# Four residual graph layers: GAT, max-aggregating GraphSAGE, GAT, mean-aggregating convolution

A Trainium2 kernel in raw Bass, and a series of changes to it. Each change is traced through the code, then its result is given.

Each engine runs its own program over the batches, and one batch passes through two GAT layers on heads `LA` and `LB`, a GraphSAGE layer with a neighbour maximum, a third GAT layer `LC`, and a mean-aggregating layer. TensorE does transposes, projections and the attention sums into `ps`; VectorE builds the weights in `Pbuf`, normalises the sums and picks neighbours eight keys at a time; ScalarE does the casts, exponentials and normalisations. GpSimd gathers neighbour rows from the DRAM `table`, and SP issues the loads, the row broadcasts and the store of `X`. Large buffers such as `WHbuf`, `xcbuf`, `Pbuf` and the PSUM banks are reused by several stages. Counting semaphores order all of it: each wait names the total that the producer has reached by that batch, tile or head, with seeds added before the loops where a double buffer starts out free.

## The inputs

The reference program's inputs, by name, type and shape:

~~~text
x: float32 [8, 2048, 128]
adj: int32 [8, 2048, 2048]
L0_gnn_W1: float32 [8, 128, 32]
L0_gnn_a1: float32 [8, 64]
L0_gnn_W2: float32 [256, 128]
L0_gnn_a2: float32 [256]
L1_gnn_W_self: float32 [128, 128]
L1_gnn_b_self: float32 [128]
L1_gnn_W_neigh: float32 [128, 128]
L1_gnn_b_neigh: float32 [128]
L1_gnn_gamma: float32 [128]
L1_gnn_beta: float32 [128]
L2_gnn_W: float32 [128, 128]
L2_gnn_a: float32 [64, 1]
L3_gnn_W: float32 [128, 128]
L3_gnn_B: float32 [128, 128]
~~~

## The kernel

This version passes the check below.

~~~python
from contextlib import ExitStack
import concourse.bass as bass
from concourse import mybir
ALU = mybir.AluOpType
ACT = mybir.ActivationFunctionType
AX = mybir.AxisListType.X
F32, BF16, F16 = mybir.dt.float32, mybir.dt.bfloat16, mybir.dt.float16
U8, U32, I32 = mybir.dt.uint8, mybir.dt.uint32, mybir.dt.int32
P = 128
EPS = 1e-5
SLOPE = 0.2
SLOPE3 = 0.1
GQ, GD = 56.0, 14.0
KEYS = 8
HALF = KEYS // 2
LOADS = 14
class Layer:
    def __init__(self, name, H, D, KB):
        self.name, self.H, self.D, self.KB = name, H, D, KB
        self.C = D + 1
        self.per_bank = 3 if D > 32 else 8
def build(nc, x, adj, W1, a1, W2, a2, Wself, bself, Wneigh, bneigh, gamma, beta, WC, aC, W3, B3, out):
    B, N, F = x.shape
    T = N // P
    LA = Layer("gat_heads", W1.shape[0], W1.shape[2], 1)
    LB = Layer("gat_out", 1, F, W1.shape[0] * W1.shape[2] // P)
    LC = Layer("gat_mid", 4, WC.shape[1] // 4, 1)
    HIDDEN = LA.H * LA.D
    KW = N + KEYS
    SP3 = 3 * F + 2
    with ExitStack() as ctx:
        def sb(name, shape, dt=F32):
            return ctx.enter_context(nc.sbuf_tensor(name, shape, dt))
        def sem(name):
            return ctx.enter_context(nc.semaphore(name))
        A = sb("A", [P, T, N], BF16)
        AT = sb("AT", [P, T, N], U8)
        X = sb("X", [P, T, F])
        Hn = sb("Hn", [P, T, F])
        Agg = sb("Agg", [P, T, F])
        WHbuf = sb("WHbuf", [P, T * LA.H * LA.C])
        xcbuf = sb("xcbuf", [P, T * HIDDEN])
        Pbuf = sb("Pbuf", [P, 2, N])
        Rb = sb("Rb", [P, 2, N])
        hT = sb("hT", [P, 2, 2, P])
        iota = sb("iota", [P, N], F16)
        ident = sb("ident", [P, P])
        identb = sb("identb", [P, P], BF16)
        offdiag = sb("offdiag", [P, P], BF16)
        ones = sb("ones", [P, P])
        before = sb("before", [T, T + 1])
        selfidx = sb("selfidx", [P, T])
        tmpi = sb("tmpi", [P, T], I32)
        shiftq = sb("shiftq", [P, 1])
        shiftd = sb("shiftd", [P, 1])
        eps = sb("eps", [P, 1])
        zero_row = sb("zero_row", [1, F])
        Wf = {}
        for L in (LA, LB, LC):
            Wf[L] = dict(cat=sb(L.name + "_cat", [P, L.KB, L.H * L.D + L.H]),
                         f1=sb(L.name + "_f1", [P, L.KB, L.H]), f2=sb(L.name + "_f2", [P, L.KB, L.H]))
        Wsn = sb("Wsn", [P, 2, F])
        W3s = sb("W3s", [P, 2, F])
        rowsb = sb("rowsb", [P, 4, F])
        deg = sb("deg", [P, T])
        lone = sb("lone", [P, T])
        selfkey = sb("selfkey", [P, T])
        aii = sb("aii", [P, T])
        small = sb("small", [P, 5, T])
        pooled = sb("pooled", [P, 2, F])
        count = sb("count", [P, 2, 1])
        stats = sb("stats", [P, T, 6])
        f2c = sb("f2c", [P, T, 8])
        q = sb("q", [P, T, 8])
        d = sb("d", [P, T, 8])
        hsum = sb("hsum", [P, LA.H * LA.C])
        hpart = sb("hpart", [P, LA.H * LA.C])
        cmax = sb("cmax", [8, 1])
        cdiag = sb("cdiag", [8, 8])
        cb = sb("cb", [P, 8])
        rden = sb("rden", [P, T])
        mdeg = sb("mdeg", [T, 2])
        mdegi = sb("mdegi", [T, 2], I32)
        cumf = sb("cumf", [1, T + 1])
        cum = sb("cum", [1, T + 1], I32)
        base = sb("base", [1, 1])
        keys8 = sb("keys8", [P, KEYS])
        idx = sb("idx", [P, KEYS], U32)
        stage_i32 = Rb[:, :, :].bitcast(I32)
        f1row, f2row = Pbuf[0:8, 0, :], Pbuf[0:8, 1, :]
        xc = xcbuf[:, :].rearrange("p (t c) -> p t c", t=T)
        Dg = xcbuf[:, 0:T * F // 2].bitcast(BF16).rearrange("p (t c) -> p t c", t=T)
        key = xcbuf[:, 0:KW // 2].bitcast(F16)
        G = xcbuf[:, KW // 2:KW // 2 + 2 * (HALF + 1) * F].rearrange("p (s f) -> p s f", f=F)
        PS3 = WHbuf[:, 0:T * SP3 // 2].bitcast(BF16).rearrange("p (t c) -> p t c", t=T)
        Aflat = Agg[:, :, :].rearrange("p t f -> p (t f)")
        Zs = Aflat[:, 0:T * LA.C]
        Es = Aflat[:, T * LA.C:T * (LA.C + LA.D)]
        Pflat = Pbuf[:, :, :].rearrange("p u n -> p (u n)")
        rest = Pbuf[:, 0, :].rearrange("p (t f) -> p t f", t=T)
        def WH(L):
            return WHbuf[:, 0:T * L.H * L.C].rearrange("p (t h c) -> p t h c", t=T, h=L.H)
        ps = ctx.enter_context(nc.psum_tensor("ps", [P, 8, 512], F32))
        psb = ps[:, :, :].rearrange("p b c -> p (b c)").bitcast(BF16).rearrange("p (b c) -> p b c", b=4)
        table = nc.dram_tensor("table", [N + 1, F], F32, kind="Internal").ap()
        rrows = nc.dram_tensor("rrows", [3, 8, N], F32, kind="Internal").ap()
        w_in = sem("w_in")
        w_fold = sem("w_fold")
        cchain = sem("cchain")
        consts = sem("consts")
        ready = sem("ready")
        settled = sem("settled")
        zero_in = sem("zero_in")
        x_in = sem("x_in")
        adj_in = [sem("adj_in0"), sem("adj_in1")]
        cast_done = sem("cast_done")
        at_ps = sem("at_ps")
        at_done = sem("at_done")
        dg_done = sem("dg_done")
        deg_ps = sem("deg_ps")
        cum_ps = sem("cum_ps")
        lv = sem("lv")
        ln = [dict(root=sem(f"ln{k}_root"), st=sem(f"ln{k}_stats"), v=sem(f"ln{k}_chain"), h=sem(f"ln{k}_done")) for k in range(5)]
        S = {L: {k: sem(f"{L.name}_{k}") for k in (
            "T",
            "hT",
            "W",
            "ev",
            "row",
            "v",
            "hs",
            "hsc",
            "cb",
            "exp",
            "rst",
            "rin0", "rin1",
            "p",
            "pe",
            "e",
            "pv",
        )} for L in (LA, LB, LC)}
        tab_in = sem("tab_in")
        keyed = sem("keyed")
        key_pad = sem("key_pad")
        found = sem("found")
        idx_ready = [sem("idx_ready0"), sem("idx_ready1")]
        got = [[sem(f"got{h * HALF + s}") for s in range(HALF)] for h in range(2)]
        reduced = sem("reduced")
        cleared = sem("cleared")
        M = {m: {k: sem(f"{m}_{k}") for k in ("T", "hT", "W", "ev", "y")} for m in ("sage", "pool")}
        part = sem("part")
        rest_done = sem("rest_done")
        ones3 = sem("ones3")
        pool_ps = sem("pool_ps")
        pool_v = sem("pool_v")
        x_done = sem("x_done")
        out_done = sem("out_done")
        LN_CHAIN, PREP_CHAIN, LV_CHAIN, POOL_CHAIN = 7, 8, 11, 4
        POST = {LA: 7, LB: 9, LC: 5}
        ACC_READ = 2
        MINNED = {LA: 5, LB: 6}
        P0 = {LA: 2 * T, LB: 0, LC: 2 * T}
        def plain(eng):
            eng.wait_ge(ready, 1)
        def settle(eng):
            eng.sem_inc(settled, 1)
        class Chain:
            def __init__(self, eng, s, start, total):
                self.eng, self.s, self.start, self.total, self.n = eng, s, start, total, 0
            def __call__(self, ins):
                self.n += 1
                ins.then_inc(self.s, 1)
                plain(self.eng)
                self.eng.wait_ge(self.s, self.start + self.n)
            def end(self):
                assert self.n == self.total, (self.n, self.total)
        block = ctx.enter_context(nc.Block())
        @block.sync
        def _(sp):
            loads = (
                (Wf[LA]["cat"][:, 0, 0:HIDDEN].rearrange("p (h d) -> p h d", h=LA.H), W1.rearrange("h f d -> f h d")),
                (Wf[LB]["cat"][:, :, 0:F], W2.rearrange("(k p) c -> p k c", p=P)),
                (Wf[LC]["cat"][:, 0, 0:F], WC),
                (Wsn[:, 0, :], Wself), (Wsn[:, 1, :], Wneigh), (W3s[:, 0, :], B3), (W3s[:, 1, :], W3),
                (rowsb[:, 0, :], bself.partition_broadcast(P)), (rowsb[:, 1, :], bneigh.partition_broadcast(P)),
                (rowsb[:, 2, :], gamma.partition_broadcast(P)), (rowsb[:, 3, :], beta.partition_broadcast(P)),
                (Pbuf[:, 0, 0:2 * HIDDEN], a1.rearrange("h d -> (h d)").partition_broadcast(P)),
                (Pbuf[:, 1, 0:2 * F], a2.partition_broadcast(P)),
                (Pbuf[:, 1, 512:512 + 2 * LC.D], aC.rearrange("d o -> (d o)").partition_broadcast(P)),
            )
            assert len(loads) == LOADS
            for dst, src in loads:
                sp.dma_start(dst, src).then_inc(w_in, 16)
            sp.wait_ge(ready, 1)
            sp.dma_start(table[0:1, :], zero_row[:, :]).then_inc(zero_in, 16)
            sp.wait_ge(zero_in, 16)
            with sp.Fori(0, B) as b:
                plain(sp)
                sp.wait_ge(out_done, b * 16)
                settle(sp)
                with sp.Fori(0, T // 2) as tt:
                    for u in range(2):
                        rows = x[bass.ds(b, 1), bass.ds(tt * (2 * P) + u * P, P), :].rearrange("o p f -> (o p) f")
                        sp.dma_start(X[:, bass.ds(tt * 2 + u, 1), :].rearrange("p o f -> p (o f)"), rows).then_inc(x_in, 16)
                        plain(sp)
                        sp.wait_ge(cast_done, b * T + tt * 2 + (u + 1))
                        src = adj[bass.ds(b, 1), bass.ds(tt * (2 * P) + u * P, P), :].rearrange("o p n -> (o p) n")
                        sp.dma_start(stage_i32[:, u, :], src).then_inc(adj_in[u], 16)
                for li, L in enumerate((LA, LB, LC)):
                    s = S[L]
                    if L is LC:
                        plain(sp)
                        sp.wait_ge(ln[1]["h"], (b + 1) * T)
                        sp.dma_start(table[1:N + 1, :].rearrange("(t p) f -> p t f", p=P), Hn[:, :, :]).then_inc(tab_in, 16)
                    plain(sp)
                    sp.wait_ge(s["exp"], (b + 1) * 3)
                    sp.dma_start(rrows[li, 0:L.H, :], f1row[0:L.H, :]).then_inc(s["rst"], 16)
                    plain(sp)
                    sp.wait_ge(s["rst"], b * 16 + 16)
                    settle(sp)
                    if L.H == 1:
                        sp.dma_start(Rb[:, 0, :], rrows[li, 0, :].partition_broadcast(P)).then_inc(s["rin0"], 16)
                    else:
                        with sp.Fori(0, L.H // 2) as hh:
                            for u in range(2):
                                plain(sp)
                                sp.wait_ge(s["p"], (b * L.H + hh * 2 + (u + 1)) * T)
                                src = rrows[li, bass.ds(hh * 2 + u, 1), :].rearrange("o n -> (o n)")
                                sp.dma_start(Rb[:, u, :], src.partition_broadcast(P)).then_inc(s[f"rin{u}"], 16)
                plain(sp)
                sp.wait_ge(x_done, b + 1)
                sp.dma_start(out[bass.ds(b, 1)].rearrange("o (t p) f -> p (o t) f", p=P), X[:, :, :]).then_inc(out_done, 16)
            sp.wait_ge(out_done, B * 16)
        @block.gpsimd
        def _(pool):
            built = [0]
            def c(ins):
                built[0] += 1
                ins.then_inc(cchain, 1)
                pool.wait_ge(cchain, built[0])
            c(pool.memset(ones[:, :], 1.0))
            c(pool.memset(shiftq[:, :], GQ))
            c(pool.memset(shiftd[:, :], GD))
            c(pool.memset(eps[:, :], EPS))
            c(pool.memset(zero_row[:, :], 0.0))
            c(pool.memset(base[:, :], 0.0))
            c(pool.affine_select(out=ident[:, :], in_=ones[:, :], compare_op=ALU.is_equal, fill=0.0, base=0,
                                 pattern=[[-1, P]], channel_multiplier=1))
            c(pool.affine_select(out=before[:, :], in_=ones[0:T, 0:T + 1], compare_op=ALU.is_gt, fill=0.0, base=0,
                                 pattern=[[1, T + 1]], channel_multiplier=-1))
            c(pool.tensor_copy(identb[:, :], ident[:, :]))
            c(pool.affine_select(out=offdiag[:, :], in_=ones[:, :], compare_op=ALU.not_equal, fill=0.0, base=0,
                                 pattern=[[-1, P]], channel_multiplier=1))
            numbers = Rb[:, 0, :].bitcast(I32)
            c(pool.iota(numbers, [[1, N]], base=1, channel_multiplier=0))
            c(pool.tensor_copy(iota[:, :], numbers))
            c(pool.iota(tmpi[:, :], [[P, T]], base=1, channel_multiplier=1))
            pool.tensor_copy(selfidx[:, :], tmpi[:, :]).then_inc(consts, 1)
            with pool.Fori(0, B) as b:
                plain(pool)
                pool.wait_ge(tab_in, b * 16 + 16)
                plain(pool)
                pool.wait_ge(lv, (b + 1) * LV_CHAIN)
                settle(pool)
                first = pool.value_load(cum[0:1, 0:1], min_val=0, max_val=1 << 20)
                last = pool.value_load(cum[0:1, T:T + 1], min_val=0, max_val=1 << 20)
                with pool.Fori(first, last) as r:
                    for half in range(2):
                        plain(pool)
                        pool.wait_ge(idx_ready[half], r + 1)
                        settle(pool)
                        for s in range(HALF):
                            k = half * HALF + s
                            pool.indirect_dma_start(
                                out=G[:, k + half + 1, :], out_offset=None, in_=table,
                                in_offset=bass.IndirectOffsetOnAxis(ap=idx[:, k:k + 1], axis=0)).then_inc(got[half][s], 16)
        @block.scalar
        def _(act):
            def norm(k, b, src, dst, func):
                plain(act)
                act.wait_ge(ln[k]["v"], b * LN_CHAIN + 5)
                act.activation(small[:, 4, :], small[:, 4, :], ACT.Sqrt, bias=eps[:, 0:1], scale=1.0 / F).then_inc(ln[k]["root"], 1)
                plain(act)
                act.wait_ge(ln[k]["v"], (b + 1) * LN_CHAIN)
                with act.Fori(0, T) as t:
                    act.activation(dst[:, bass.ds(t, 1), :], src[:, bass.ds(t, 1), :], func,
                                   bias=small[:, 1, bass.ds(t, 1)], scale=small[:, 0, bass.ds(t, 1)]).then_inc(ln[k]["h"], 1)
            def prepare(L, b):
                s = S[L]
                with act.Fori(0, T // 2) as tt:
                    for u in range(2):
                        n = b * T + tt * 2 + u
                        plain(act)
                        act.wait_ge(s["T"], n + 1)
                        act.wait_ge(s["W"], n + 1)
                        act.activation(hT[:, u, 0:L.KB, :], ps[:, u, 0:L.KB * P].rearrange("p (k c) -> p k c", k=L.KB),
                                       ACT.Copy).then_inc(s["hT"], 1)
                    for u in range(2):
                        n = b * T + tt * 2 + u
                        plain(act)
                        act.wait_ge(s["W"], n + 3)
                        for k, row in enumerate((f1row, f2row)):
                            act.activation(row[0:L.H, bass.ds(tt * (2 * P) + u * P, P)],
                                           ps[0:L.H, 4 + u, k * P:(k + 1) * P], ACT.Copy).then_inc(s["row"], 1)
                plain(act)
                act.wait_ge(s["hs"], b + 1)
                act.activation(hsum[:, 0:L.H * L.C], ps[:, 6, 0:L.H * L.C], ACT.Copy).then_inc(s["hsc"], 1)
                plain(act)
                act.wait_ge(s["v"], b * PREP_CHAIN + 7)
                act.activation(q[:, :, 0:L.H], f2c[:, :, 0:L.H], ACT.Exp, bias=shiftq[:, 0:1], scale=1 - SLOPE).then_inc(s["exp"], 1)
                act.activation(d[:, :, 0:L.H], f2c[:, :, 0:L.H], ACT.Exp, bias=shiftd[:, 0:1], scale=SLOPE).then_inc(s["exp"], 1)
                act.activation(f1row[0:L.H, :], f2row[0:L.H, :], ACT.Exp, bias=shiftq[0:L.H, 0:1], scale=1.0).then_inc(s["exp"], 1)
            def elu_exp(L, n):
                plain(act)
                act.wait_ge(S[L]["pv"], n * POST[L] + MINNED[L] + 2 * POST[L])
                E = Es if L is LA else xcbuf[:, 0:T * L.D]
                act.activation(E, E, ACT.Exp).then_inc(S[L]["e"], 1)
            def operands(m, b, results):
                with act.Fori(0, T // 2) as tt:
                    for u in range(2):
                        n = b * T + tt * 2 + u
                        plain(act)
                        act.wait_ge(M[m]["T"], n + 1)
                        act.wait_ge(M[m]["W"], n + 1)
                        act.activation(hT[:, u, :, :], ps[:, u, 0:2 * P].rearrange("p (k c) -> p k c", k=2),
                                       ACT.Copy).then_inc(M[m]["hT"], 1)
                    if results:
                        for u in range(2):
                            plain(act)
                            act.wait_ge(M[m]["W"], b * T + tt * 2 + (u + 3))
                            act.activation(Agg[:, bass.ds(tt * 2 + u, 1), :],
                                           ps[:, 2 + u, 0:F].rearrange("p (o f) -> p o f", o=1), ACT.Copy).then_inc(M[m]["ev"], 1)
            act.sem_inc(cast_done, 2)
            for L in (LA, LB, LC):
                act.sem_inc(S[L]["hT"], 2)
                act.sem_inc(S[L]["row"], 4)
            for m in ("sage", "pool"):
                act.sem_inc(M[m]["hT"], 2)
            act.sem_inc(M["pool"]["ev"], 2)
            act.wait_ge(ready, 1)
            with act.Fori(0, B) as b:
                with act.Fori(0, T // 2) as tt:
                    for u in range(2):
                        plain(act)
                        act.wait_ge(adj_in[u], (b * (T // 2) + tt + 1) * 16)
                        act.activation(A[:, bass.ds(tt * 2 + u, 1), :], stage_i32[:, u, :].rearrange("p (o n) -> p o n", o=1),
                                       ACT.Copy, accum_out=deg[:, bass.ds(tt * 2 + u, 1)]).then_inc(cast_done, 1)
                norm(0, b, X, Hn, ACT.Relu)
                prepare(LA, b)
                with act.Fori(0, LA.H) as h:
                    elu_exp(LA, b * LA.H + h)
                prepare(LB, b)
                elu_exp(LB, b)
                norm(1, b, X, Hn, ACT.Relu)
                operands("sage", b, False)
                norm(4, b, Agg, Agg, ACT.Identity)
                norm(2, b, X, Hn, ACT.Relu)
                prepare(LC, b)
                norm(3, b, X, Hn, ACT.Relu)
                plain(act)
                act.wait_ge(ln[3]["h"], (b + 1) * T)
                act.activation(PS3[:, :, 0:F], Hn[:, :, :], ACT.Copy).then_inc(part, 1)
                for k in (1, 2):
                    plain(act)
                    act.wait_ge(rest_done, b * 2 + k)
                    act.activation(PS3[:, :, k * F:(k + 1) * F], rest, ACT.Copy).then_inc(part, 1)
                operands("pool", b, True)
        @block.vector
        def _(dve):
            def statistics(k, b, src):
                settle(dve)
                with dve.Fori(0, T) as t:
                    dve.bn_stats(stats[:, bass.ds(t, 1), :].rearrange("p o c -> p (o c)"),
                                 src[:, bass.ds(t, 1), :].rearrange("p o c -> p (o c)")).then_inc(ln[k]["st"], 1)
                plain(dve)
                dve.wait_ge(ln[k]["st"], (b + 1) * T)
                v = Chain(dve, ln[k]["v"], b * LN_CHAIN, LN_CHAIN)
                mean_e, m2_e, mean_o, m2_o = (stats[:, :, i] for i in (1, 2, 4, 5))
                v(dve.tensor_tensor(small[:, 2, :], mean_e, mean_o, ALU.add))
                v(dve.tensor_tensor(small[:, 3, :], mean_e, mean_o, ALU.subtract))
                v(dve.tensor_tensor(small[:, 4, :], m2_e, m2_o, ALU.add))
                v(dve.scalar_tensor_tensor(small[:, 3, :], small[:, 3, :], F / 4, small[:, 3, :], ALU.mult, ALU.mult))
                v(dve.tensor_tensor(small[:, 4, :], small[:, 4, :], small[:, 3, :], ALU.add))
                plain(dve)
                dve.wait_ge(ln[k]["root"], b + 1)
                v(dve.reciprocal(small[:, 0, :], small[:, 4, :]))
                v(dve.scalar_tensor_tensor(small[:, 1, :], small[:, 2, :], -0.5, small[:, 0, :], ALU.mult, ALU.mult))
                v.end()
            def prepare(L, b):
                s, wh = S[L], WH(L)
                settle(dve)
                with dve.Fori(0, T // 2) as tt:
                    for u in range(2):
                        n = b * T + tt * 2 + u
                        plain(dve)
                        dve.wait_ge(s["W"], n + 3)
                        dve.tensor_copy(wh[:, bass.ds(tt * 2 + u, 1), :, 0:L.D].rearrange("p o h d -> p (o h) d"),
                                        ps[:, 2 + u, 0:L.H * L.D].rearrange("p (h d) -> p h d", h=L.H)).then_inc(s["ev"], 1)
                        dve.tensor_copy(f2c[:, bass.ds(tt * 2 + u, 1), 0:L.H].rearrange("p o h -> p (o h)"),
                                        ps[:, 2 + u, L.H * L.D:L.H * L.D + L.H]).then_inc(s["ev"], 1)
                v = Chain(dve, s["v"], b * PREP_CHAIN, PREP_CHAIN)
                plain(dve)
                dve.wait_ge(s["ev"], (b + 1) * 2 * T + 4)
                v(dve.memset(wh[:, :, :, L.D:L.C], 1.0))
                v(dve.tensor_reduce(hpart[:, 0:L.H * L.C], wh.rearrange("p t h c -> p (h c) t"), AX, ALU.add))
                plain(dve)
                dve.wait_ge(s["row"], (b + 1) * 2 * T + 4)
                v(dve.tensor_reduce(cmax[0:L.H, :], f2row[0:L.H, :], AX, ALU.max))
                v(dve.tensor_scalar(cdiag[0:L.H, 0:L.H], ident[0:L.H, 0:L.H], cmax[0:L.H, 0:1], None, ALU.mult))
                v(dve.tensor_scalar(f1row[0:L.H, :], f1row[0:L.H, :], cmax[0:L.H, 0:1], -(1 - SLOPE), ALU.add, ALU.mult))
                v(dve.tensor_scalar(f2row[0:L.H, :], f1row[0:L.H, :], 0.0, None, ALU.min))
                plain(dve)
                dve.wait_ge(s["cb"], b + 1)
                v(dve.tensor_tensor(f2c[:, :, 0:L.H], f2c[:, :, 0:L.H],
                                    ps[:, 7, 0:L.H].rearrange("p (o h) -> p o h", o=1).broadcast_to([P, T, L.H]), ALU.subtract))
                plain(dve)
                dve.wait_ge(s["exp"], b * 3 + 2)
                v(dve.tensor_tensor(wh, wh, d[:, :, 0:L.H].rearrange("p t (h o) -> p t h o", o=1).broadcast_to([P, T, L.H, L.C]),
                                    ALU.mult))
                v.end()
            def weigh(L, slot, loaded, h, hn, between=None):
                s = S[L]
                plain(dve)
                dve.wait_ge(s[f"rin{slot}"], loaded)
                for jb in range(T):
                    plain(dve)
                    dve.wait_ge(s["pe"], hn * T + (jb + 1))
                    dve.scalar_tensor_tensor(Pbuf[:, jb % 2, :], Rb[:, slot, :], q[:, jb, h], AT[:, jb, :],
                                             ALU.max, ALU.mult).then_inc(s["p"], 1)
                    if jb == 3 and between:
                        between()
            def finish(L, slot, h, hn):
                s, C = S[L], L.C
                v = Chain(dve, s["pv"], (hn + 2) * POST[L], POST[L])
                Z = Pflat[:, 0:T * C] if L is LB else Zs[:, 0:T * C]
                E = (xcbuf[:, 0:T * L.D] if L is LB else Es).rearrange("p (t c) -> p t c", c=L.D)
                zt = Z.rearrange("p (t c) -> p t c", c=C)
                o = zt[:, :, 0:L.D]
                hs = hsum[:, 0:C] if L is LB else hsum[:, bass.ds(h * C, C)]
                plain(dve)
                dve.wait_ge(s["pe"], (hn + 1) * T + 2)
                v(dve.tensor_tensor(zt, lone[:, :].rearrange("p (t o) -> p t o", o=1).broadcast_to([P, T, C]),
                                    hs.rearrange("p (o c) -> p o c", o=1).broadcast_to([P, T, C]), ALU.mult))
                if L is LB:
                    full, w = T // L.per_bank, L.per_bank * C
                    zf = Z[:, 0:full * w].rearrange("p (b c) -> p b c", b=full)
                    v(dve.tensor_tensor(zf, zf, ps[:, 0:full, 0:w], ALU.add))
                    v(dve.tensor_tensor(Z[:, full * w:], Z[:, full * w:], ps[:, full, 0:T * C - full * w], ALU.add))
                else:
                    zf = Z.rearrange("p (b c) -> p b c", b=2)
                    v(dve.tensor_tensor(zf, zf, ps[:, 2 * slot:2 * slot + 2, 0:L.per_bank * C], ALU.add))
                v(dve.reciprocal(rden[:, :], zt[:, :, L.D]))
                v(dve.tensor_tensor(o, o, rden[:, :].rearrange("p (t o) -> p t o", o=1).broadcast_to([P, T, L.D]), ALU.mult))
                if L is LC:
                    xs = X[:, :, bass.ds(h * L.D, L.D)]
                    v(dve.tensor_tensor(xs, xs, o, ALU.add))
                else:
                    v(dve.tensor_scalar(E, o, 0.0, None, ALU.min))
                    plain(dve)
                    dve.wait_ge(s["e"], hn + 1)
                    v(dve.scalar_tensor_tensor(E, o, 0.0, E, ALU.max, ALU.add))
                    if L is LA:
                        v(dve.tensor_scalar(xc[:, :, bass.ds(h * L.D, L.D)], E, -1.0, None, ALU.add))
                    else:
                        v(dve.scalar_tensor_tensor(Hn[:, :, :], E, -1.0, Hn[:, :, :], ALU.add, ALU.add))
                        v(dve.tensor_tensor(X[:, :, :], X[:, :, :], Hn[:, :, :], ALU.add))
                v.end()
            def heads(L, b):
                settle(dve)
                with dve.Fori(0, L.H // 2) as hh:
                    h0, h1 = hh * 2, hh * 2 + 1
                    n0, n1 = b * L.H + hh * 2, b * L.H + hh * 2 + 1
                    loaded = (b * (L.H // 2) + hh + 1) * 16
                    weigh(L, 0, loaded, bass.ds(h0, 1), n0)
                    weigh(L, 1, loaded, bass.ds(h1, 1), n1, between=lambda: finish(L, 0, h0, n0))
                    finish(L, 1, h1, n1)
            def tile_keys(t, n):
                v = Chain(dve, keyed, n * 3, 3)
                v(dve.tensor_tensor(key[:, 0:N], A[:, t, :], iota[:, :], ALU.mult))
                blk = key[:, bass.ds(t * P, P)] if not isinstance(t, int) else key[:, t * P:(t + 1) * P]
                v(dve.tensor_tensor(blk, blk, offdiag[:, :], ALU.mult))
                own = selfkey[:, t:t + 1] if isinstance(t, int) else selfkey[:, bass.ds(t, 1)]
                v(dve.tensor_copy(key[:, N:N + 1], own))
                v.end()
                settle(dve)
            def greatest(r):
                ins = dve.max(keys8[:, :], key[:, :])
                ins.then_inc(found, 1)
                plain(dve)
                dve.wait_ge(found, r * 2 + 1)
            def remove(r):
                dve.match_replace(key[:, :], keys8[:, :], key[:, :], 0.0).then_inc(found, 1)
                plain(dve)
                dve.wait_ge(found, r * 2 + 2)
                settle(dve)
            def reduce(half, n, dst):
                plain(dve)
                for s in range(HALF):
                    dve.wait_ge(got[half][s], n * 16)
                rows = G[:, half * (HALF + 1):(half + 1) * (HALF + 1), :].rearrange("p s f -> p f s")
                dve.tensor_reduce(dst, rows, AX, ALU.max).then_inc(reduced, 1)
                plain(dve)
                dve.wait_ge(reduced, n * 2 + (half + 1))
            def indices(half):
                dve.tensor_copy(idx[:, half * HALF:(half + 1) * HALF], keys8[:, half * HALF:(half + 1) * HALF]
                                ).then_inc(idx_ready[half], 1)
            best = (G[:, 0, :], G[:, HALF + 1, :])
            def rounds(t):
                lo = dve.value_load(cum[0:1, t:t + 1] if isinstance(t, int) else cum[0:1, bass.ds(t, 1)], min_val=0, max_val=1 << 20)
                hi = dve.value_load(cum[0:1, t + 1:t + 2] if isinstance(t, int) else cum[0:1, bass.ds(t + 1, 1)], min_val=0, max_val=1 << 20)
                with dve.Fori(lo + 1, hi) as r:
                    greatest(r)
                    for half in range(2):
                        reduce(half, r, best[1 - half])
                        indices(half)
                    remove(r)
                return hi
            def end_tile(t, n, hi, following):
                reduce(0, hi, best[1])
                if following:
                    indices(0)
                dst = Agg[:, t, :] if isinstance(t, int) else Agg[:, bass.ds(t, 1), :].rearrange("p o f -> p (o f)")
                reduce(1, hi, dst)
                dve.memset(best[0], 0.0).then_inc(cleared, 1)
                plain(dve)
                dve.wait_ge(cleared, n + 1)
                settle(dve)
                if following:
                    indices(1)
            def neighbours(b):
                tile_keys(0, b * T)
                first = dve.value_load(cum[0:1, 0:1], min_val=0, max_val=1 << 20)
                greatest(first)
                indices(0)
                indices(1)
                remove(first)
                with dve.Fori(0, T - 1) as t:
                    hi = rounds(t)
                    tile_keys(t + 1, b * T + t + 1)
                    greatest(hi)
                    end_tile(t, b * T + t, hi, True)
                    remove(hi)
                hi = rounds(T - 1)
                end_tile(T - 1, b * T + T - 1, hi, False)
            dve.wait_ge(consts, 1)
            dve.wait_ge(w_in, LOADS * 16)
            folded = [0]
            def f(ins):
                folded[0] += 1
                ins.then_inc(w_fold, 1)
                dve.wait_ge(w_fold, folded[0])
            prod = Hn[:, :, :].rearrange("p t f -> p (t f)")
            for L, av in ((LA, Pbuf[:, 0, 0:2 * HIDDEN].rearrange("p (h e d) -> p h e d", h=LA.H, e=2)),
                          (LB, Pbuf[:, 1, 0:2 * F].rearrange("p (h e d) -> p h e d", h=1, e=2)),
                          (LC, Pbuf[:, 1, 512:512 + 2 * LC.D].rearrange("p (h e d) -> p h e d", h=1, e=2))):
                w = Wf[L]
                for k in range(L.KB):
                    for e, dst in ((0, w["f1"]), (1, w["f2"])):
                        wv = w["cat"][:, k, 0:L.H * L.D].rearrange("p (h d) -> p h d", h=L.H)
                        pv = prod[:, 0:L.H * L.D].rearrange("p (h d) -> p h d", h=L.H)
                        vec = av[:, :, e, :] if L is not LC else av[:, 0:1, e, :].broadcast_to([P, L.H, L.D])
                        f(dve.tensor_tensor(pv, wv, vec, ALU.mult))
                        f(dve.tensor_reduce(dst[:, k, :], pv, AX, ALU.add))
                    f(dve.tensor_copy(w["cat"][:, k, L.H * L.D:], w["f2"][:, k, :]))
            f(dve.tensor_tensor(rowsb[:, 0, :], rowsb[:, 0, :], rowsb[:, 1, :], ALU.add))
            for L in (LA, LB, LC):
                dve.sem_inc(S[L]["ev"], 4)
                dve.sem_inc(S[L]["pv"], 2 * POST[L])
                if P0[L]:
                    dve.sem_inc(S[L]["p"], P0[L])
            dve.sem_inc(at_done, 2)
            dve.sem_inc(reduced, 2)
            dve.sem_inc(M["sage"]["ev"], 2)
            dve.sem_inc(pool_v, 2 * POOL_CHAIN)
            dve.memset(keys8[:, :], 0.0).then_inc(ready, 1)
            dve.wait_ge(ready, 1)
            with dve.Fori(0, B) as b:
                with dve.Fori(0, T // 2) as tt:
                    for u in range(2):
                        n = b * T + tt * 2 + u
                        plain(dve)
                        dve.wait_ge(at_ps, n + 1)
                        dve.tensor_copy(AT[:, :, bass.ds(tt * (2 * P) + u * P, P)],
                                        psb[:, u, :].rearrange("p (j i) -> p j i", j=T)).then_inc(at_done, 1)
                        dve.tensor_tensor(Dg[:, bass.ds(tt * 2 + u, 1), :].rearrange("p o c -> p (o c)"),
                                          A[:, bass.ds(tt * 2 + u, 1), bass.ds(tt * (2 * P) + u * P, P)].rearrange("p o c -> p (o c)"),
                                          identb[:, :], ALU.mult).then_inc(dg_done, 1)
                v = Chain(dve, lv, b * LV_CHAIN, LV_CHAIN)
                plain(dve)
                dve.wait_ge(dg_done, (b + 1) * T)
                v(dve.tensor_reduce(aii[:, :], Dg, AX, ALU.add))
                v(dve.tensor_scalar(lone[:, :], deg[:, :], 0.0, None, ALU.is_equal))
                v(dve.tensor_tensor(aii[:, :], deg[:, :], aii[:, :], ALU.subtract))
                v(dve.scalar_tensor_tensor(selfkey[:, :], aii[:, :], 0.0, selfidx[:, :], ALU.is_equal, ALU.mult))
                plain(dve)
                dve.wait_ge(deg_ps, b + 1)
                v(dve.tensor_reduce(mdeg[:, 0:1], ps[0:T, 4, 0:P], AX, ALU.max))
                v(dve.tensor_scalar(mdegi[:, 0:1], mdeg[:, 0:1], float(KEYS - 1), None, ALU.add))
                v(dve.tensor_scalar(mdegi[:, 1:2], mdegi[:, 0:1], 3, None, ALU.arith_shift_right))
                v(dve.tensor_scalar(mdeg[:, 1:2], mdegi[:, 1:2], 2.0, None, ALU.max))
                plain(dve)
                dve.wait_ge(cum_ps, b + 1)
                v(dve.tensor_scalar(cumf[:, :], ps[0:1, 5, 0:T + 1], base[:, 0:1], None, ALU.add))
                v(dve.tensor_copy(cum[:, :], cumf[:, :]))
                v(dve.tensor_copy(base[:, :], cumf[:, T:T + 1]))
                v.end()
                plain(dve)
                dve.wait_ge(x_in, (b + 1) * T * 16)
                statistics(0, b, X)
                prepare(LA, b)
                heads(LA, b)
                prepare(LB, b)
                weigh(LB, 0, (b + 1) * 16, slice(0, 1), b)
                finish(LB, 0, 0, b)
                statistics(1, b, X)
                dve.memset(key[:, N:KW], 0.0).then_inc(key_pad, 1)
                dve.memset(best[0], 0.0).then_inc(key_pad, 1)
                plain(dve)
                dve.wait_ge(key_pad, b * 2 + 2)
                neighbours(b)
                with dve.Fori(0, T // 2) as tt:
                    for u in range(2):
                        plain(dve)
                        dve.wait_ge(M["sage"]["W"], b * T + tt * 2 + (u + 3))
                        dve.tensor_tensor(Agg[:, bass.ds(tt * 2 + u, 1), :].rearrange("p o f -> p (o f)"), ps[:, 2 + u, 0:F],
                                          rowsb[:, 0, :], ALU.add).then_inc(M["sage"]["ev"], 1)
                plain(dve)
                dve.wait_ge(M["sage"]["ev"], (b + 1) * T + 2)
                statistics(4, b, Agg)
                v = Chain(dve, M["sage"]["y"], b * 3, 3)
                plain(dve)
                dve.wait_ge(ln[4]["h"], (b + 1) * T)
                for op, row in ((ALU.mult, 2), (ALU.add, 3)):
                    v(dve.tensor_tensor(Agg[:, :, :], Agg[:, :, :],
                                        rowsb[:, row:row + 1, :].broadcast_to([P, T, F]), op))
                v(dve.scalar_tensor_tensor(X[:, :, :], Agg[:, :, :], 0.0, X[:, :, :], ALU.max, ALU.add))
                v.end()
                statistics(2, b, X)
                prepare(LC, b)
                heads(LC, b)
                statistics(3, b, X)
                dve.memset(PS3[:, :, 3 * F:SP3], 1.0).then_inc(ones3, 1)
                plain(dve)
                dve.wait_ge(part, b * 3 + 1)
                dve.tensor_tensor(rest, Hn[:, :, :], PS3[:, :, 0:F], ALU.subtract).then_inc(rest_done, 1)
                plain(dve)
                dve.wait_ge(part, b * 3 + 2)
                dve.tensor_tensor(rest, rest, PS3[:, :, F:2 * F], ALU.subtract).then_inc(rest_done, 1)
                with dve.Fori(0, T // 2) as tt:
                    for u in range(2):
                        n = b * T + tt * 2 + u
                        plain(dve)
                        dve.wait_ge(pool_ps, n + 1)
                        v = Chain(dve, pool_v, (n + 2) * POOL_CHAIN, POOL_CHAIN)
                        v(dve.tensor_scalar(count[:, u, :], ps[:, 4 + u, 3 * F:3 * F + 1], 1.0, None, ALU.max))
                        v(dve.reciprocal(count[:, u, :], count[:, u, :]))
                        v(dve.tensor_reduce(pooled[:, u, :], ps[:, 4 + u, 0:3 * F].rearrange("p (k f) -> p f k", k=3), AX, ALU.add))
                        v(dve.tensor_scalar(pooled[:, u, :], pooled[:, u, :], count[:, u, :], None, ALU.mult))
                        v.end()
                v = Chain(dve, M["pool"]["y"], b, 1)
                plain(dve)
                dve.wait_ge(M["pool"]["ev"], (b + 1) * T + 2)
                v(dve.scalar_tensor_tensor(Agg[:, :, :], Agg[:, :, :], SLOPE3, Agg[:, :, :], ALU.mult, ALU.max))
                dve.tensor_tensor(X[:, :, :], X[:, :, :], Agg[:, :, :], ALU.add).then_inc(x_done, 1)
        @block.tensor
        def _(pe):
            def prepare(L, b, source, arrived):
                s, w = S[L], Wf[L]
                W = L.H * L.D + L.H
                if not arrived:
                    plain(pe)
                    pe.wait_ge(S[LA]["pv"], ((b + 1) * LA.H + 2) * POST[LA])
                for tt in range(T // 2):
                    for u in range(2):
                        n = b * T + tt * 2 + u
                        plain(pe)
                        if arrived:
                            pe.wait_ge(arrived, n + 1)
                        pe.wait_ge(s["hT"], n + 1)
                        for k in range(L.KB):
                            ins = pe.transpose(ps[:, u, k * P:(k + 1) * P],
                                               source[:, tt * 2 + u, k * P:(k + 1) * P],
                                               ident[:, :])
                        ins.then_inc(s["T"], 1)
                    for u in range(2):
                        n = b * T + tt * 2 + u
                        plain(pe)
                        pe.wait_ge(s["hT"], n + 3)
                        pe.wait_ge(s["ev"], n * 2 + 2)
                        pe.wait_ge(s["row"], n * 2 + 2)
                        for k in range(L.KB):
                            pe.matmul(ps[:, 2 + u, 0:W], hT[:, u, k, :], w["cat"][:, k, :], start=k == 0, stop=k == L.KB - 1)
                        for e, wf in enumerate((w["f1"], w["f2"])):
                            for k in range(L.KB):
                                ins = pe.matmul(ps[0:L.H, 4 + u, e * P:(e + 1) * P], wf[:, k, :], hT[:, u, k, :],
                                                start=k == 0, stop=k == L.KB - 1)
                        ins.then_inc(s["W"], 1)
                plain(pe)
                pe.wait_ge(s["v"], b * PREP_CHAIN + 2)
                pe.matmul(ps[:, 6, 0:L.H * L.C], ones[:, :], hpart[:, 0:L.H * L.C], start=True, stop=True).then_inc(s["hs"], 1)
                plain(pe)
                pe.wait_ge(s["v"], b * PREP_CHAIN + 4)
                pe.matmul(ps[:, 7, 0:L.H], ones[0:L.H, :], cdiag[0:L.H, 0:L.H], start=True, stop=True).then_inc(s["cb"], 1)
            def sums(L, bank, h, hn):
                s = S[L]
                wh = WH(L)
                if L is not LB:
                    plain(pe)
                    pe.wait_ge(s["pv"], hn * POST[L] + ACC_READ)
                for jb in range(T):
                    plain(pe)
                    pe.wait_ge(s["p"], hn * T + (jb + 1 + P0[L]))
                    rhs = wh[:, jb, h, :] if isinstance(h, int) else wh[:, jb, bass.ds(h, 1), :].rearrange("p o c -> p (o c)")
                    for i in range(T):
                        c0 = i % L.per_bank * L.C
                        ins = pe.matmul(ps[:, bank + i // L.per_bank, c0:c0 + L.C], Pbuf[:, jb % 2, i * P:(i + 1) * P], rhs,
                                        start=(jb == 0 and i % L.per_bank == 0), stop=(jb == T - 1), skip_group_check=True)
                    ins.then_inc(s["pe"], 1)
            def heads(L, b):
                plain(pe)
                pe.wait_ge(S[L]["v"], (b + 1) * PREP_CHAIN)
                settle(pe)
                with pe.Fori(0, L.H // 2) as hh:
                    for u in range(2):
                        sums(L, 2 * u, hh * 2 + u, b * L.H + hh * 2 + u)
            def square(m, b, second, arrived, weights):
                s = M[m]
                for tt in range(T // 2):
                    if m == "pool":
                        for u in range(2):
                            n = b * T + tt * 2 + u
                            plain(pe)
                            pe.wait_ge(pool_v, n * POOL_CHAIN + POOL_CHAIN)
                            for k in range(T):
                                ins = pe.matmul(ps[:, 4 + u, 0:3 * F + 1],
                                                A[:, k, (tt * 2 + u) * P:(tt * 2 + u + 1) * P],
                                                PS3[:, k, 0:3 * F + 1], start=k == 0, stop=k == T - 1)
                            ins.then_inc(pool_ps, 1)
                    for u in range(2):
                        n = b * T + tt * 2 + u
                        plain(pe)
                        pe.wait_ge(s["hT"], n + 1)
                        if m == "pool":
                            pe.wait_ge(pool_v, (n + 3) * POOL_CHAIN)
                        pe.transpose(ps[:, u, 0:P], Hn[:, tt * 2 + u, :], ident[:, :])
                        sec = pooled[:, u, :] if m == "pool" else Agg[:, tt * 2 + u, :]
                        pe.transpose(ps[:, u, P:2 * P], sec, ident[:, :]).then_inc(s["T"], 1)
                    for u in range(2):
                        n = b * T + tt * 2 + u
                        plain(pe)
                        pe.wait_ge(s["hT"], n + 3)
                        pe.wait_ge(s["ev"], n + 1)
                        for k in range(2):
                            ins = pe.matmul(ps[:, 2 + u, 0:F], hT[:, u, k, :], weights[:, k, :], start=k == 0, stop=k == 1)
                        ins.then_inc(s["W"], 1)
            for L in (LA, LB, LC):
                pe.sem_inc(S[L]["W"], 2)
                pe.sem_inc(S[L]["pe"], 2)
            for m in ("sage", "pool"):
                pe.sem_inc(M[m]["W"], 2)
            pe.wait_ge(ready, 1)
            with pe.Fori(0, B) as b:
                with pe.Fori(0, T // 2) as tt:
                    for u in range(2):
                        n = b * T + tt * 2 + u
                        plain(pe)
                        pe.wait_ge(cast_done, n + 3)
                        pe.wait_ge(at_done, n + 1)
                        for jb in range(T):
                            ins = pe.transpose(psb[:, u, jb * P:(jb + 1) * P],
                                               A[:, bass.ds(tt * 2 + u, 1), jb * P:(jb + 1) * P].rearrange("p o c -> p (o c)"),
                                               identb[:, :])
                        ins.then_inc(at_ps, 1)
                pe.transpose(ps[0:T, 4, 0:P], deg[:, :], ident[:, :]).then_inc(deg_ps, 1)
                plain(pe)
                pe.wait_ge(lv, b * LV_CHAIN + 8)
                settle(pe)
                pe.matmul(ps[0:1, 5, 0:T + 1], mdeg[:, 1:2], before[:, :], start=True, stop=True).then_inc(cum_ps, 1)
                prepare(LA, b, Hn, ln[0]["h"])
                heads(LA, b)
                prepare(LB, b, xc, None)
                plain(pe)
                pe.wait_ge(S[LB]["v"], (b + 1) * PREP_CHAIN)
                sums(LB, 0, 0, b)
                plain(pe)
                pe.wait_ge(cleared, (b + 1) * T)
                square("sage", b, Agg, None, Wsn)
                prepare(LC, b, Hn, ln[2]["h"])
                heads(LC, b)
                plain(pe)
                pe.wait_ge(part, (b + 1) * 3)
                pe.wait_ge(ones3, b + 1)
                square("pool", b, None, None, W3s)
_INS = ["x", "adj", "L0_gnn_W1", "L0_gnn_a1", "L0_gnn_W2", "L0_gnn_a2", "L1_gnn_W_self", "L1_gnn_b_self", "L1_gnn_W_neigh",
        "L1_gnn_b_neigh", "L1_gnn_gamma", "L1_gnn_beta", "L2_gnn_W", "L2_gnn_a", "L3_gnn_W", "L3_gnn_B"]
def kernel(**inputs):
    import concourse.bacc as bacc
    import numpy as np
    from concourse.bass_utils import run_bass_kernel_spmd
    nc = bacc.Bacc("TRN2", target_bir_lowering=False, num_devices=1)
    arrays, args = {}, []
    for name in _INS:
        a = np.ascontiguousarray(inputs[name])
        arrays["in_" + name] = a
        args.append(nc.dram_tensor("in_" + name, a.shape, mybir.dt.from_np(a.dtype), kind="ExternalInput").ap())
    out = nc.dram_tensor("out", inputs["x"].shape, F32, kind="ExternalOutput").ap()
    build(nc, *args, out)
    r = run_bass_kernel_spmd(nc, [arrays], core_ids=[0])
    return r.results[0]["out"]
~~~

## The check

Each version is built for the chip and then run in the instruction-level simulator with its race detector on. The run must end, and the outputs must be finite and agree with the reference within bounds. A version can fail by a data race (a PSUM bank conflict among them), a semaphore race, a deadlock, NaN or inf, wrong values, a read of memory that it has not written, or a refusal by the build. The simulator fills memory that was never written with NaN and refuses most reads of bytes that still belong to an earlier tile.

## Change 1, to the kernel above

This one passes the check and is taken as given; a later change starts from it.

~~~diff
--- before.py
+++ after.py
@@ -368,7 +368,6 @@
         @block.vector
         def _(dve):
             def statistics(k, b, src):
-                settle(dve)
                 with dve.Fori(0, T) as t:
                     dve.bn_stats(stats[:, bass.ds(t, 1), :].rearrange("p o c -> p (o c)"),
                                  src[:, bass.ds(t, 1), :].rearrange("p o c -> p (o c)")).then_inc(ln[k]["st"], 1)
@@ -388,7 +387,6 @@
                 v.end()
             def prepare(L, b):
                 s, wh = S[L], WH(L)
-                settle(dve)
                 with dve.Fori(0, T // 2) as tt:
                     for u in range(2):
                         n = b * T + tt * 2 + u
@@ -466,7 +464,6 @@
                         v(dve.tensor_tensor(X[:, :, :], X[:, :, :], Hn[:, :, :], ALU.add))
                 v.end()
             def heads(L, b):
-                settle(dve)
                 with dve.Fori(0, L.H // 2) as hh:
                     h0, h1 = hh * 2, hh * 2 + 1
                     n0, n1 = b * L.H + hh * 2, b * L.H + hh * 2 + 1
@@ -482,7 +479,6 @@
                 own = selfkey[:, t:t + 1] if isinstance(t, int) else selfkey[:, bass.ds(t, 1)]
                 v(dve.tensor_copy(key[:, N:N + 1], own))
                 v.end()
-                settle(dve)
             def greatest(r):
                 ins = dve.max(keys8[:, :], key[:, :])
                 ins.then_inc(found, 1)
~~~

## Change 2, to the kernel above

~~~diff
--- before.py
+++ after.py
@@ -18,7 +18,8 @@
     def __init__(self, name, H, D, KB):
         self.name, self.H, self.D, self.KB = name, H, D, KB
         self.C = D + 1
-        self.per_bank = 3 if D > 32 else 8
+        self.width = max(self.C, 128)
+        self.per_bank = 512 // self.width
 def build(nc, x, adj, W1, a1, W2, a2, Wself, bself, Wneigh, bneigh, gamma, beta, WC, aC, W3, B3, out):
     B, N, F = x.shape
     T = N // P
@@ -38,7 +39,7 @@
         X = sb("X", [P, T, F])
         Hn = sb("Hn", [P, T, F])
         Agg = sb("Agg", [P, T, F])
-        WHbuf = sb("WHbuf", [P, T * LA.H * LA.C])
+        WHbuf = sb("WHbuf", [P, T * LA.H * LA.C + LA.width - LA.C])
         xcbuf = sb("xcbuf", [P, T * HIDDEN])
         Pbuf = sb("Pbuf", [P, 2, N])
         Rb = sb("Rb", [P, 2, N])
@@ -194,9 +195,10 @@
             sp.wait_ge(ready, 1)
             sp.dma_start(table[0:1, :], zero_row[:, :]).then_inc(zero_in, 16)
             sp.wait_ge(zero_in, 16)
+            sp.sem_inc(out_done, 16)
             with sp.Fori(0, B) as b:
                 plain(sp)
-                sp.wait_ge(out_done, b * 16)
+                sp.wait_ge(out_done, b * 16 + 16)
                 settle(sp)
                 with sp.Fori(0, T // 2) as tt:
                     for u in range(2):
@@ -230,7 +232,7 @@
                 plain(sp)
                 sp.wait_ge(x_done, b + 1)
                 sp.dma_start(out[bass.ds(b, 1)].rearrange("o (t p) f -> p (o t) f", p=P), X[:, :, :]).then_inc(out_done, 16)
-            sp.wait_ge(out_done, B * 16)
+            sp.wait_ge(out_done, B * 16 + 16)
         @block.gpsimd
         def _(pool):
             built = [0]
@@ -447,8 +449,8 @@
                     v(dve.tensor_tensor(zf, zf, ps[:, 0:full, 0:w], ALU.add))
                     v(dve.tensor_tensor(Z[:, full * w:], Z[:, full * w:], ps[:, full, 0:T * C - full * w], ALU.add))
                 else:
-                    zf = Z.rearrange("p (b c) -> p b c", b=2)
-                    v(dve.tensor_tensor(zf, zf, ps[:, 2 * slot:2 * slot + 2, 0:L.per_bank * C], ALU.add))
+                    acc = ps[:, 4 * slot:4 * slot + 4, :].rearrange("p b (t c) -> p (b t) c", c=L.width)[:, :, 0:C]
+                    v(dve.tensor_tensor(zt, zt, acc, ALU.add))
                 v(dve.reciprocal(rden[:, :], zt[:, :, L.D]))
                 v(dve.tensor_tensor(o, o, rden[:, :].rearrange("p (t o) -> p t o", o=1).broadcast_to([P, T, L.D]), ALU.mult))
                 if L is LC:
@@ -563,6 +565,7 @@
                         f(dve.tensor_reduce(dst[:, k, :], pv, AX, ALU.add))
                     f(dve.tensor_copy(w["cat"][:, k, L.H * L.D:], w["f2"][:, k, :]))
             f(dve.tensor_tensor(rowsb[:, 0, :], rowsb[:, 0, :], rowsb[:, 1, :], ALU.add))
+            f(dve.memset(WHbuf[:, T * LA.H * LA.C:], 0.0))
             for L in (LA, LB, LC):
                 dve.sem_inc(S[L]["ev"], 4)
                 dve.sem_inc(S[L]["pv"], 2 * POST[L])
@@ -703,17 +706,16 @@
                 pe.matmul(ps[:, 7, 0:L.H], ones[0:L.H, :], cdiag[0:L.H, 0:L.H], start=True, stop=True).then_inc(s["cb"], 1)
             def sums(L, bank, h, hn):
                 s = S[L]
-                wh = WH(L)
                 if L is not LB:
                     plain(pe)
                     pe.wait_ge(s["pv"], hn * POST[L] + ACC_READ)
                 for jb in range(T):
                     plain(pe)
                     pe.wait_ge(s["p"], hn * T + (jb + 1 + P0[L]))
-                    rhs = wh[:, jb, h, :] if isinstance(h, int) else wh[:, jb, bass.ds(h, 1), :].rearrange("p o c -> p (o c)")
+                    rhs = WHbuf[:, bass.ds(h * L.C + jb * L.H * L.C, L.width)]
                     for i in range(T):
-                        c0 = i % L.per_bank * L.C
-                        ins = pe.matmul(ps[:, bank + i // L.per_bank, c0:c0 + L.C], Pbuf[:, jb % 2, i * P:(i + 1) * P], rhs,
+                        c0 = i % L.per_bank * L.width
+                        ins = pe.matmul(ps[:, bank + i // L.per_bank, c0:c0 + L.width], Pbuf[:, jb % 2, i * P:(i + 1) * P], rhs,
                                         start=(jb == 0 and i % L.per_bank == 0), stop=(jb == T - 1), skip_group_check=True)
                     ins.then_inc(s["pe"], 1)
             def heads(L, b):
@@ -722,7 +724,7 @@
                 settle(pe)
                 with pe.Fori(0, L.H // 2) as hh:
                     for u in range(2):
-                        sums(L, 2 * u, hh * 2 + u, b * L.H + hh * 2 + u)
+                        sums(L, 4 * u, hh * 2 + u, b * L.H + hh * 2 + u)
             def square(m, b, second, arrived, weights):
                 s = M[m]
                 for tt in range(T // 2):
~~~

The change widens each matmul in `sums` to `L.width` columns, gives each head slot four banks, pads `WHbuf`, and seeds `out_done` with 16. Two things are to be checked: whether the extra columns read from `WHbuf` are always written and stay out of the sums `finish` takes, and whether banks 4 to 7 have no other pending reader or writer when slot 1 starts.

`F` is 128 and `T` is 16, so `LC` has `C` 33 and `L.width` 128; `LB` has `C` 129 and reads nothing extra. For `LA` the last `rhs` starts at `(T * H - 1) * C` and ends exactly at the padded end of `WHbuf`. `prepare(LA, b)` fills all columns before the pad, and the pad's `memset` precedes `ready`. For `LC` the last slice ends at 2112 - 33 + 128 = 2207, inside that filled buffer. Each `rhs` column feeds its own PSUM column, and `acc` takes `[:, :, 0:C]`, so the extras stay out.

`prepare` leaves readers on banks 4 to 7. PE's wait for `(b + 1) * PREP_CHAIN` includes step 3, behind every `row` copy, step 7, which reads bank 7, and step 8, behind `exp`, whose instructions follow the `hsum` copy in ScalarE's strict FIFO queue. Between heads, `hn * POST[L] + ACC_READ` against a seed of `2 * POST[L]` means head `hn - 2` has been read out. `prepare(LB, ...)` waits for every `LA` finish, and the pool stage for `part`, after every `LC` finish. The `out_done` seed appears in both waits.

Verdict: it passes the check.

Result: the version passed the check.

## Change 3, to the kernel above

~~~diff
--- before.py
+++ after.py
@@ -194,9 +194,10 @@
             sp.wait_ge(ready, 1)
             sp.dma_start(table[0:1, :], zero_row[:, :]).then_inc(zero_in, 16)
             sp.wait_ge(zero_in, 16)
+            sp.sem_inc(out_done, 16)
             with sp.Fori(0, B) as b:
                 plain(sp)
-                sp.wait_ge(out_done, b * 16)
+                sp.wait_ge(out_done, b * 16 + 16)
                 settle(sp)
                 with sp.Fori(0, T // 2) as tt:
                     for u in range(2):
~~~

The change adds 16 to `out_done` before the batch loop and raises the wait at the top of each batch by 16. Two things are to be checked: whether the wait at the top of batch `b` covers the store of batch `b - 1` before `X` is reloaded, and whether the closing `sp.wait_ge(out_done, B * 16)` covers the last store to `out`.

Before the loop SP adds 16 to `out_done`, and each batch's store of `X` adds 16 when it has landed. At the top of batch `b` the seed and `b` stores make `b * 16 + 16`, which is the value the raised wait asks for. The next store is issued only after that wait, so no later store can fill the count in its place. `X` is therefore reloaded only after the store of batch `b - 1` has read it.

The closing line is still `sp.wait_ge(out_done, B * 16)`. At the top of the last batch, `b` = `B - 1`, the loop's own wait already asked for `(B - 1) * 16 + 16`, which is `B * 16`. That value was reached before the last store was issued, so the closing wait passes at once.

The last store then raises `out_done` from `B * 16` to `B * 16 + 16`, and SP, the only engine that waits on this semaphore, is not held for it. The program can end while the last batch's rows of `out` are still in flight, with their increments ordered before nothing.

Verdict: it fails with a semaphore race.

Result: the version failed with a semaphore race.

~~~text
SemaphoreRace: The program ends on core 0 but no engine of the core is ordered after these semaphore increments. Wait for each on core 0 before the program ends (a plain Pool drain also waits for Pool's own DMAs):
  semaphore $220 out_done: SP (I-263) (incremented it to 144)
~~~

## Change 4, on top of change 2

~~~diff
--- before.py
+++ after.py
@@ -10,7 +10,7 @@
 EPS = 1e-5
 SLOPE = 0.2
 SLOPE3 = 0.1
-GQ, GD = 56.0, 14.0
+GQ, GD = 40.0, 10.0
 KEYS = 8
 HALF = KEYS // 2
 LOADS = 14
@@ -706,6 +706,7 @@
                 pe.matmul(ps[:, 7, 0:L.H], ones[0:L.H, :], cdiag[0:L.H, 0:L.H], start=True, stop=True).then_inc(s["cb"], 1)
             def sums(L, bank, h, hn):
                 s = S[L]
+                wh = WH(L)
                 if L is not LB:
                     plain(pe)
                     pe.wait_ge(s["pv"], hn * POST[L] + ACC_READ)
~~~

The change lowers the exponent shifts `GQ` and `GD` to 40 and 10 and assigns `wh = WH(L)` in `sums`. Two things are to be checked: whether the shifts cancel between the weighted sums and the denominator that `finish` divides by, and whether the exponentials in `q`, `d` and `f1row` and their products stay within float32's range.

With g as f2 minus `cmax`, `q` is exp(0.8g + `GQ`), `d` is exp(0.2g + `GD`), and `f1row` becomes exp(min(-0.8(f1 + cmax), 0) + `GQ`). Both operands of `ALU.max` carry the factor of `GQ`, and step 8 of `prepare` multiplies `wh`, its column of ones included, by `d`. Numerator and `zt[:, :, L.D]` thus share e^50, which `rden` divides out. `hsum` is formed from step 2, before `d` is applied, and `lone` is 1 only where `deg` is 0 and the weighted sums are zero, so shifted and unshifted terms never mix. The shifts cancel.

Since g and the `min` are at most 0, `q` and `f1row` are at most e^40 and `d` at most e^10. A product is at most e^50, about 5e21, and 2048 of them about 1e25, far under 3.4e38. Downwards, each neighbour contributes at least e^(50 + g), so one neighbour with g above -137 keeps the denominator above e^-87, a normal float32 number. `wh = WH(L)` is a view that the matmuls do not use.

Verdict: it passes the check.

Result: the version passed the check.

## Change 5, on top of change 1

~~~diff
--- before.py
+++ after.py
@@ -197,11 +197,9 @@
             with sp.Fori(0, B) as b:
                 plain(sp)
                 sp.wait_ge(out_done, b * 16)
-                settle(sp)
+                sp.dma_start(X[:, :, :], x[bass.ds(b, 1)].rearrange("o (t p) f -> p (o t) f", p=P)).then_inc(x_in, 16)
                 with sp.Fori(0, T // 2) as tt:
                     for u in range(2):
-                        rows = x[bass.ds(b, 1), bass.ds(tt * (2 * P) + u * P, P), :].rearrange("o p f -> (o p) f")
-                        sp.dma_start(X[:, bass.ds(tt * 2 + u, 1), :].rearrange("p o f -> p (o f)"), rows).then_inc(x_in, 16)
                         plain(sp)
                         sp.wait_ge(cast_done, b * T + tt * 2 + (u + 1))
                         src = adj[bass.ds(b, 1), bass.ds(tt * (2 * P) + u * P, P), :].rearrange("o p n -> (o p) n")
@@ -217,7 +215,6 @@
                     sp.dma_start(rrows[li, 0:L.H, :], f1row[0:L.H, :]).then_inc(s["rst"], 16)
                     plain(sp)
                     sp.wait_ge(s["rst"], b * 16 + 16)
-                    settle(sp)
                     if L.H == 1:
                         sp.dma_start(Rb[:, 0, :], rrows[li, 0, :].partition_broadcast(P)).then_inc(s["rin0"], 16)
                     else:
@@ -479,6 +476,7 @@
                 own = selfkey[:, t:t + 1] if isinstance(t, int) else selfkey[:, bass.ds(t, 1)]
                 v(dve.tensor_copy(key[:, N:N + 1], own))
                 v.end()
+                settle(dve)
             def greatest(r):
                 ins = dve.max(keys8[:, :], key[:, :])
                 ins.then_inc(found, 1)
@@ -489,14 +487,14 @@
                 plain(dve)
                 dve.wait_ge(found, r * 2 + 2)
                 settle(dve)
-            def reduce(half, n, dst):
+            def reduce(half, r, dst):
                 plain(dve)
                 for s in range(HALF):
-                    dve.wait_ge(got[half][s], n * 16)
+                    dve.wait_ge(got[half][s], r * 16 + 16)
                 rows = G[:, half * (HALF + 1):(half + 1) * (HALF + 1), :].rearrange("p s f -> p f s")
                 dve.tensor_reduce(dst, rows, AX, ALU.max).then_inc(reduced, 1)
                 plain(dve)
-                dve.wait_ge(reduced, n * 2 + (half + 1))
+                dve.wait_ge(reduced, r * 2 + (half + 1))
             def indices(half):
                 dve.tensor_copy(idx[:, half * HALF:(half + 1) * HALF], keys8[:, half * HALF:(half + 1) * HALF]
                                 ).then_inc(idx_ready[half], 1)
@@ -507,16 +505,16 @@
                 with dve.Fori(lo + 1, hi) as r:
                     greatest(r)
                     for half in range(2):
-                        reduce(half, r, best[1 - half])
+                        reduce(half, r - 1, best[1 - half])
                         indices(half)
                     remove(r)
                 return hi
             def end_tile(t, n, hi, following):
-                reduce(0, hi, best[1])
+                reduce(0, hi - 1, best[1])
                 if following:
                     indices(0)
                 dst = Agg[:, t, :] if isinstance(t, int) else Agg[:, bass.ds(t, 1), :].rearrange("p o f -> p (o f)")
-                reduce(1, hi, dst)
+                reduce(1, hi - 1, dst)
                 dve.memset(best[0], 0.0).then_inc(cleared, 1)
                 plain(dve)
                 dve.wait_ge(cleared, n + 1)
@@ -565,7 +563,6 @@
                 if P0[L]:
                     dve.sem_inc(S[L]["p"], P0[L])
             dve.sem_inc(at_done, 2)
-            dve.sem_inc(reduced, 2)
             dve.sem_inc(M["sage"]["ev"], 2)
             dve.sem_inc(pool_v, 2 * POOL_CHAIN)
             dve.memset(keys8[:, :], 0.0).then_inc(ready, 1)
@@ -601,7 +598,7 @@
                 v(dve.tensor_copy(base[:, :], cumf[:, T:T + 1]))
                 v.end()
                 plain(dve)
-                dve.wait_ge(x_in, (b + 1) * T * 16)
+                dve.wait_ge(x_in, b * 16 + 16)
                 statistics(0, b, X)
                 prepare(LA, b)
                 heads(LA, b)
@@ -715,7 +712,6 @@
             def heads(L, b):
                 plain(pe)
                 pe.wait_ge(S[L]["v"], (b + 1) * PREP_CHAIN)
-                settle(pe)
                 with pe.Fori(0, L.H // 2) as hh:
                     for u in range(2):
                         sums(L, 2 * u, hh * 2 + u, b * L.H + hh * 2 + u)
@@ -770,7 +766,6 @@
                 pe.transpose(ps[0:T, 4, 0:P], deg[:, :], ident[:, :]).then_inc(deg_ps, 1)
                 plain(pe)
                 pe.wait_ge(lv, b * LV_CHAIN + 8)
-                settle(pe)
                 pe.matmul(ps[0:1, 5, 0:T + 1], mdeg[:, 1:2], before[:, :], start=True, stop=True).then_inc(cum_ps, 1)
                 prepare(LA, b, Hn, ln[0]["h"])
                 heads(LA, b)
~~~

The change loads `X` with one DMA per batch, drops several `settle` calls, restores the one in `tile_keys`, and recounts `reduce` from zero without the seed of `reduced`. Two things are to be checked: whether `reduce` waits for exactly its own gathers and its own write at every call, and whether `out_done` and `x_in` still order the load against the store before it and the reads after it.

In `rounds`, `r` starts at `lo + 1`. `reduce(half, r - 1, ...)` waits on `got` for 16r, the total after r rounds of gathers, and on `reduced` for 2(r - 1) + `half` + 1, the unseeded total including its own write; with `lo` at least 0 that is never below 1. `end_tile` passes `hi - 1`: the `got` waits become 16`hi`, and the `reduced` waits 2`hi` - 1 for half 0 and 2`hi` for half 1. Each count is the right one when it runs.

One DMA per batch adds 16 to `x_in`, and VectorE waits for `b * 16 + 16`. The load is issued behind `sp.wait_ge(out_done, b * 16)`, after all `b` earlier stores. That place holds.

What decides is the bound on 2`hi` - 1. `hi` is loaded with `min_val=0`, so the range begins at -1. `end_tile` is built twice, inside the `T - 1` loop and after it, and both half-0 waits on `reduced` may be negative by their bounds. The build refuses them. On a chip `mdeg[:, 1:2]` is at least 2.0, so `hi` is at least 2 and the wait would do no harm.

Verdict: the build refuses it.

Result: the version was refused by the build.

~~~text
negative_wait: it waits on a semaphore against a negative constant, or a register that may be negative, for which a chip waits for ever: leave such a wait out: ['DVE_tmp_2207', 'DVE_tmp_2325']
loaded_wait: it waits on a semaphore against a value that is loaded from memory and that nothing bounds; a chip waits for ever on a negative one: load it with value_load(min_val=, max_val=), which asserts them, or wait against max(value, 0): ['DVE_tmp_2207', 'DVE_tmp_2325']
~~~
